# A change to a kernel

A Trainium2 kernel in raw Bass. Each change is traced through the code before it is run; then its result is given, and at the end why.

## The inputs

From the reference program:

~~~python
kernel_name = 'mk_adaln_d1_jaxref_r4_f0587b'
_drawn_inputs = setup_inputs
def setup_inputs(seed: int=0):
    np.random.seed(seed)
    _w = jnp.asarray
    def _L0_attn_setup():
        import jax, jax.numpy as jnp
        import numpy as np
        B, S, E, H, P = (2, 512, 256, 16, 512)
        HD = E // H
        key = jax.random.key(seed)
        ks = jax.random.split(key, 10)
        std = E ** (-0.5)
        x = jax.random.normal(ks[0], (B, S, E), jnp.float32)
        Wq = jax.random.normal(ks[1], (E, E), jnp.float32) * std
        Wk = jax.random.normal(ks[2], (E, E), jnp.float32) * std
        Wv = jax.random.normal(ks[3], (E, E), jnp.float32) * std
        Wo = jax.random.normal(ks[4], (E, E), jnp.float32) * std
        rel_key = jax.random.normal(ks[5], (P, HD), jnp.float32) * 0.02
        z = jnp.zeros((E,), jnp.float32)
        return {'x': x, 'Wq': Wq, 'bq': z, 'Wk': Wk, 'bk': z, 'Wv': Wv, 'bv': z, 'Wo': Wo, 'bo': z, 'rel_key': rel_key}
    _L0_attn_in = _L0_attn_setup()
    def _L0_ffn_setup():
        import jax, jax.numpy as jnp
        import numpy as np
        B, S, D, O, E, K = (2, 512, 256, 256, 8, 2)
        key = jax.random.key(seed)
        ks = jax.random.split(key, 6)
        def w(k, shape, fan_in):
            return jax.random.normal(k, shape, jnp.float32) * fan_in ** (-0.5)
        return {'x': jax.random.normal(ks[0], (B, S, D), jnp.float32), 'gate_w': w(ks[1], (E, D), D), 'gate_b': jnp.zeros((E,), jnp.float32), 'w1': w(ks[2], (E, D, O), D), 'b1': jnp.zeros((E, O), jnp.float32), 'w2': w(ks[3], (E, O, O), O), 'b2': jnp.zeros((E, O), jnp.float32), 'w3': w(ks[4], (E, O, O), O), 'b3': jnp.zeros((E, O), jnp.float32)}
    _L0_ffn_in = _L0_ffn_setup()
    _L0_c = _w((lambda *s: np.random.randn(*s).astype(np.float32) * 0.05)(4, 256))
    _L0_wmod = _w((lambda *s: np.random.randn(*s).astype(np.float32) * 0.05)(256, 6 * 256) * 256 ** (-0.5))
    _d = {'L0_attn_x': _L0_attn_in['x'], 'L0_attn_Wq': _L0_attn_in['Wq'], 'L0_attn_bq': _L0_attn_in['bq'], 'L0_attn_Wk': _L0_attn_in['Wk'], 'L0_attn_bk': _L0_attn_in['bk'], 'L0_attn_Wv': _L0_attn_in['Wv'], 'L0_attn_bv': _L0_attn_in['bv'], 'L0_attn_Wo': _L0_attn_in['Wo'], 'L0_attn_bo': _L0_attn_in['bo'], 'L0_attn_rel_key': _L0_attn_in['rel_key'], 'L0_ffn_gate_w': _L0_ffn_in['gate_w'], 'L0_ffn_gate_b': _L0_ffn_in['gate_b'], 'L0_ffn_w1': _L0_ffn_in['w1'], 'L0_ffn_b1': _L0_ffn_in['b1'], 'L0_ffn_w2': _L0_ffn_in['w2'], 'L0_ffn_b2': _L0_ffn_in['b2'], 'L0_ffn_w3': _L0_ffn_in['w3'], 'L0_ffn_b3': _L0_ffn_in['b3'], 'L0_c': _L0_c, 'L0_wmod': _L0_wmod}
    _x0 = _d['L0_attn_x']
    _d['L0_attn_x'] = jax.random.normal(jax.random.fold_in(jax.random.key(seed), 1), (4, 2048, 256), dtype=_x0.dtype)
    del _x0
    return _d
def setup_inputs(seed=0):
    import zlib
    import numpy as np
    out = dict(_drawn_inputs(seed))
    spreads = {'L0_attn_bq': (0.0, 2.0),
     'L0_attn_bk': (0.0, 2.0),
     'L0_attn_bv': (0.0, 0.305),
     'L0_attn_bo': (0.0, 0.323),
     'L0_ffn_gate_b': (0.0, 0.611),
     'L0_ffn_b1': (0.0, 2.0),
     'L0_ffn_b2': (0.0, 2.0),
     'L0_ffn_b3': (0.0, 0.8)}
    factors = {'L0_attn_rel_key': 53.731, 'L0_ffn_w1': 2.689}
    for name, (base, spread) in spreads.items():
        noise = np.random.default_rng([zlib.crc32(name.encode()), seed]).standard_normal(out[name].shape)
        drawn = base * np.exp(spread * noise) if base else spread * noise
        out[name] = jnp.asarray(drawn.astype(out[name].dtype))
    for name, factor in factors.items():
        out[name] = (out[name] * factor).astype(out[name].dtype)
    return out
~~~

## The kernel

This version passes the check below. Parts that the changes do not touch are left out, as marked.

~~~python
from contextlib import ExitStack
import concourse.bass as bass
from concourse import mybir
ALU = mybir.AluOpType
ACT = mybir.ActivationFunctionType
AX = mybir.AxisListType
F32 = mybir.dt.float32
F16 = mybir.dt.float16
U32 = mybir.dt.uint32
B, S, E = 4, 2048, 256
H, D, W = 16, 16, 512
P = 128
# ... lines 13 to 15 left out
CH = 512
CPB = S // CH
NX = 8
# ... lines 19 to 25 left out
NJ = W // P + 1
# ... lines 27 to 31 left out
SLOTS, HQ, XQ = 4, P // 2, P // 4
NG = HQ // G
VN = D + 1
QS_IN, QE_IN = 8 * 16, 8 * G * 16
class PhaseMemory:
# ... lines 37 to 44 left out
    def sb(self, name, shape, dt=F32):
        return self.ctx.enter_context(self.nc.sbuf_tensor(f"{self.tag}_{name}", shape, dt))
    def ps(self, name, shape):
        return self.ctx.enter_context(self.nc.psum_tensor(f"{self.tag}_{name}", shape, F32))
    def sem(self, name):
        self.taken.append(self.nc.alloc_semaphore(name=f"{self.tag}_{name}"))
        return self.taken[-1]
    def sems(self, name, n):
        return [self.sem(f"{name}{i}") for i in range(n)]
class ForAttention:
    def __init__(self, a):
        self.kn = a.sb("kn", [P, NB, H, P], F16)
        self.vn = a.sb("vn", [P, NB, H, VN])
        self.qs = a.sb("qs", [P, SLOTS, H, HQ], F16)
        self.qe = a.sb("qe", [P, 2, 2, H, HQ], F16)
        self.qx = a.sb("qx", [P, SLOTS, 2, NG, H, G], F16)
        self.spread = a.sem("spread")
        self.kv_in, self.qs_in, self.qe_in = a.sems("kv_in", NB), a.sems("qs_in", SLOTS), a.sems("qe_in", 2)
class ForProjection:
    def __init__(self, a):
# ... lines 65 to 67 left out
        self.x = a.sb("x", [P, 2, CH // P, E])
        self.weights, self.biases, self.x_first = a.sem("weights"), a.sem("biases"), a.sems("x_first", 2)
# ... lines 70 to 78 left out
def load_queries(sp, io, att, n):
    s = n % SLOTS
    for half in range(2):
        for u in range(2):
            for r, rows in ((D, 2 * D), (0, D)):
                sp.dma_start(att.qs[64 * half + r:64 * half + r + rows, s, u * HH:(u + 1) * HH, :],
                             io["s_q"][n, u, 0:rows, :, half * HQ:(half + 1) * HQ]).then_inc(att.qs_in[s], 16)
def load_groups(sp, io, att, n):
    for half in range(2):
        for part in range(2):
            for u in range(2):
                for i in range(G):
                    row = 64 * half + i * D
                    sp.dma_start(att.qe[row:row + D, n % 2, part, u * HH:(u + 1) * HH, :],
                                 io["s_q"][n, u, part * D:(part + 1) * D, :, half * HQ:(half + 1) * HQ]).then_inc(att.qe_in[n % 2], 16)
# ... lines 94 to 98 left out
def phase_modulation(nc, io, keep, prj, att):
    with PhaseMemory(nc, "mod") as a:
# ... lines 101 to 112 left out
        relh = a.sb("relh", [D, RELW], F16)
        rell = a.sb("rell", [D, RELW], F16)
        tick = a.sb("tick", [P, B])
        pm = a.ps("pm", [P, 12, B])
        pg = [a.ps(f"pg{i}", [P, 2, E]) for i in range(4)]
        loaded, wloaded = a.sem("loaded"), a.sem("wloaded")
        pool_step, act_exp, dve_step = a.sem("pool_step"), a.sem("act_exp"), a.sem("dve_step")
        silu_ready, mod_ready, gate_ready = a.sem("silu_ready"), a.sem("mod_ready"), a.sem("gate_ready")
        gate_taken, rows_ready = a.sem("gate_taken"), a.sem("rows_ready")
        rel_ready, table_out, table_in = a.sem("rel_ready"), a.sem("table_out"), a.sem("table_in")
        with nc.Block() as block:
            @block.sync
            def _(sp):
# ... lines 126 to 128 left out
                xv = io["x"].rearrange("b (c j p) e -> (b c) p j e", j=CH // P, p=P)
# ... lines 130 to 147 left out
            def _(pool):
# ... lines 149 to 167 left out
                for half in range(2):
# ... lines 169 to 174 left out
                    link(pool.affine_select(out=keep["later"][rows], in_=keep["later"][rows], compare_op=ALU.is_ge, fill=0.0, base=-1 - HQ * half,
                                            pattern=[[-XQ, 2], [1, P]], channel_multiplier=-1))
                    link(pool.affine_select(out=keep["equal"][rows], in_=keep["equal"][rows], compare_op=ALU.is_equal, fill=0.0, base=0,
                                            pattern=[[0, H], [1, XQ]], channel_multiplier=-1))
# ... lines 179 to 184 left out
            def _(act):
# ... lines 186 to 188 left out
            def _(dve):
# ... lines 190 to 206 left out
                dve.tensor_copy(keep["shift_a"][:, :, :], pm[:, 0:2, :])
                dve.tensor_scalar(keep["scale_a"][:, :, :], pm[:, 2:4, :], 1.0, None, ALU.add)
# ... lines 209 to 226 left out
            def _(pe):
                pe.wait_ge(silu_ready, 1)
                pe.wait_ge(wloaded, 16)
                for n in range(12):
                    for eh in range(EH):
                        last = pe.matmul(pm[:, n, :], wmod[:, eh, n * P:(n + 1) * P], silu[:, eh, :],
                                         start=(eh == 0), stop=(eh == EH - 1))
                last.then_inc(mod_ready, 1)
                for pair, taken, ready in (((2, 5), None, gate_ready), ((3, 4), gate_taken, rows_ready)):
                    for b in range(B):
                        if taken:
                            pe.wait_ge(taken, b + 1)
                        for k, kind in enumerate(pair):
                            for eh in range(EH):
                                last = pe.matmul(pg[b][:, k, :], silu_b[:, eh, b, :],
                                                 wmod[:, eh, kind * E:(kind + 1) * E],
                                                 start=(eh == 0), stop=(eh == EH - 1))
                        last.then_inc(ready, 1)
def inverse_root(dve, out, sd, ve, t1, t2, step, n):
    dve.reciprocal(t1, sd).then_inc(step, 1)
    dve.wait_ge(step, n + 1)
    dve.tensor_tensor(t2, t1, ve, ALU.mult).then_inc(step, 1)
    dve.wait_ge(step, n + 2)
    dve.scalar_tensor_tensor(out=t2, in0=t2, scalar=-0.5, in1=t1, op0=ALU.mult, op1=ALU.mult).then_inc(step, 1)
    dve.wait_ge(step, n + 3)
    dve.scalar_tensor_tensor(out=out, in0=t2, scalar=1.5, in1=t1, op0=ALU.add, op1=ALU.mult).then_inc(step, 1)
    dve.wait_ge(step, n + 4)
def phase_project(nc, io, keep, memory, prj, att):
    with memory as a:
        JT = CH // P
# ... lines 257 to 263 left out
        hf, hs = a.sb("hf", [P, 2, EH, CH]), a.sb("hs", [P, 2, 2, EH, CH], F16)
        ws = a.sb("ws", [P, 3, 2, EH, E], F16)
        qf = a.sb("qf", [P, 4, CH])
        hi = a.sb("hi", [P, 4, CH], F16)
        lo = a.sb("lo", [P, 4, CH], F16)
        vx = att.vn[:, NB - JT:NB]
        tp = [a.ps(f"tp{i}", [P, CH]) for i in range(EH)]
        qp = [a.ps(f"qp{i}", [P, CH]) for i in range(4)]
# ... lines 272 to 274 left out
        ln_step, once = a.sem("ln_step"), a.sem("once")
        w_hi, w_split = a.sem("w_hi"), a.sem("w_split")
# ... lines 277 to 288 left out
        with nc.Block() as block:
            @block.gpsimd
            def _(pool):
# ... lines 292 to 321 left out
            def _(dve):
# ... lines 323 to 347 left out
                def values(it):
                    for n in range(2):
                        dve.wait_ge(vp_done[n], it + 1)
                        if it:
                            dve.wait_ge(vx_out[n], it * 16)
                        for j in range(2):
                            last = dve.tensor_tensor(vx[:, 2 * n + j, :, 0:D],
                                                     vp[n][:, j, :].rearrange("p (h d) -> p h d", d=D),
                                                     bv[:, :].rearrange("p (h d) -> p h d", d=D), ALU.add)
                        last.then_inc(vx_done[n], 1)
                dve.wait_ge(biases, 64)
                dve.tensor_tensor(bkr[:, :], bk[:, :], r0[:, :], ALU.add).then_inc(once, 1)
                for n, w in enumerate((wq, wk, wv)):
# ... lines 361 to 364 left out
                for it in range(NK):
                    if it + 2 < NK:
                        norm(it + 2)
                    values(it)
            @block.scalar
            def _(act):
# ... lines 371 to 374 left out
                def modulate(it):
# ... lines 376 to 385 left out
                    act.activation(hs[:, s, 0], hf[:, s], ACT.Copy).then_inc(h_hi[s], 1)
                def split(it, n):
# ... lines 388 to 394 left out
                    act.activation(hi[:, n, :], qf[:, n, :], ACT.Copy).then_inc(hi_done[n], 1)
                act.wait_ge(weights, 48)
                for n, w in enumerate((wq, wk, wv)):
                    act.activation(ws[:, n, 0], w[:, :, :], ACT.Copy).then_inc(w_hi, 1)
# ... lines 399 to 410 left out
            def _(pe):
# ... lines 412 to 449 left out
            def _(sp):
                for it in range(NK):
                    for n in range(4):
                        for part, (buf, done, out) in enumerate(((hi, hi_done, hi_out), (lo, lo_done, lo_out))):
# ... lines 454 to 480 left out
def phase_attention(nc, io, keep, memory, first):
    AHEAD, NBUF, JT = 2, 3, 4
# ... lines 483 to 485 left out
    near = lambda i, j: i - j < NJ
    pairs_before = lambda n: n // NB * (NB * (NB + 1) // 2) + n % NB * (n % NB + 1) // 2
    last_pair = lambda n: pairs_before(n + 1) - 1
    def key_order(i):
        js = list(reversed(range(i + 1)))
        close, distant = [j for j in js if near(i, j)], [j for j in js if not near(i, j)]
        mixed = [j for pair in zip(close, distant) for j in pair]
        return mixed + close[len(distant):] + distant[len(close):]
    def max_steps(n):
        i, out = n % NB, []
        js = key_order(i)
        for at, j in enumerate(js):
            other = at and near(i, js[at - 1]) != near(i, j)
            out += [("near" if near(i, j) else "far", n, j, x, None if at == 0 else x + 1 if other else 4) for x in range(4)]
# ... lines 500 to 502 left out
    def token_steps(n, first):
        out = []
        if 0 <= n - 1 < NBLK:
            out += [(max(share, first + step), (kind, n - 1))
                    for share, step, kind in ((0.15, 0.03, "norm"), (0.35, 0.1, "back"), (0.5, 0.17, "out"))]
# ... lines 508 to 515 left out
    place_time = lambda i, j, part: 1.1 if part == 2 else 1.1 if near(i, j) else 0.25
    step_time = {"near": 0.32, "far": 0.13, "turn": 0.44, "rows": 0.12, "norm": 0.44, "back": 0.22, "out": 0.43,
                 "turn_h": 0.22, "logit": 0.9, "count": 0.3}
    plan, number, turning = {}, 0, []
    for n in range(-AHEAD, NBLK + TAIL):
# ... lines 521 to 524 left out
        tokens = token_steps(n, sum(places[:3]) / sum(places) if 0 <= n < NBLK else 0)
        late = turn_steps(n + AHEAD) if maxima and (n + 1) % NB == 0 else []
        end = 0.4 if late else 1.0
        line = [((at - s[3] % 2 + 0.5) / len(maxima) * end, 0, at, s) for at, s in enumerate(maxima)]
        line += [((at + 0.7) / 5.5 * 0.45, 1, at, s) for at, s in enumerate(turning)]
        line += [(share, 3, at, s) for at, (share, s) in enumerate(tokens)]
        line += [(0.5 + 0.05 * at if n > 0 else 2 + at, 2, at, s) for at, s in enumerate(late)]
        plan[n], numbers = [], ([], [], [])
        now, place = places[0], 0
        for share, kind, at, s in sorted(line, key=lambda s: s[:3]):
            while place + 1 < len(places) and (now < share * total or s[0] == "norm" and place < 2):
                place += 1
                now += places[place]
            now += step_time[s[0]]
            behind = None
            if kind < 3:
                behind = numbers[kind][-s[4]] if s[4] else None
                numbers[kind].append(number)
            plan[n].append((number, behind, s[:4] if kind < 3 else s, place))
            number += 1
        turning = [] if late or not maxima else turn_steps(n + AHEAD)
    last_max = {}
    for steps in plan.values():
        for m, _, s, _ in steps:
# ... lines 549 to 554 stand in the diff
        for n in range(-AHEAD, NBLK + TAIL):
            step(n)
            for place in range(3 * (n % NB + 1) if 0 <= n < NBLK else 1):
                j, part = place // 3, place % 3
                if 0 <= n < NBLK:
                    k = pairs_before(n) + j
                    if part < 2:
                        score(n, j, k, part)
                    elif j:
                        weigh(n, j - 1, k - 1)
                    elif n:
                        weigh(n - 1, (n - 1) % NB, k - 1)
                elif n == NBLK:
                    weigh(n - 1, (n - 1) % NB, pairs_before(n) - 1)
                for number, behind, s, at in plan[n]:
                    if at == place:
                        bank(number, behind, *s)
    with memory as a:
        kn, vn, qs, qe, qx = first.kn, first.vn, first.qs, first.qe, first.qx
        kx = a.sb("kx", [P, AHEAD, H, P], F16)
        nought = a.sb("nought", [P, P], F16)
        pt = a.sb("pt", [P, 2, H, P])
# ... lines 577 to 582 stand in the diff
        before, ones = a.sb("before", [P, P]), a.sb("ones", [P, P])
        x = a.sb("x", [P, 4, E])
        rs, at, aT = a.sb("rs", [P, H]), a.sb("at", [P, E]), a.sb("aT", [P, EH, P])
        stats, mv = a.sb("stats", [P, 6]), a.sb("mv", [P, 2])
        tick, ve, r0, r1, halfway = (a.sb(n, [P, 1]) for n in ("tick", "ve", "r0", "r1", "halfway"))
        rstd, shift = a.sb("rstd", [P, 1]), a.sb("shift", [P, 1])
        h = a.sb("h", [P, RING, E])
        hT = a.sb("hT", [P, EH, JT, P])
        lg, sh, ex, o1, o2, place = (a.sb(n, [P, JT, NX]) for n in ("lg", "sh", "ex", "o1", "o2", "place"))
        both, so_far = a.sb("both", [P, JT, NX]), a.sb("so_far", [P, JT + 1, NX])
        top, topf = a.sb("top", [P, JT, 8]), a.sb("topf", [P, JT, 8])
        topi = a.sb("topi", [P, JT, 8], U32)
        sums, rsum = a.sb("sums", [P, JT]), a.sb("rsum", [P, JT])
        ps = [a.ps(f"ps{t}", [P, 2, CH]) for t in range(2)]
        po = a.ps("po", [P, 4, P])
        pm = [a.ps(f"pm{n}", [P, CH]) for n in range(NBUF)]
        kv_in, qs_in, qe_in, spread = first.kv_in, first.qs_in, first.qe_in, first.spread
        made, cleared, weights, kx_in = a.sem("filled"), a.sem("cleared"), a.sem("weights"), a.sem("kx_in")
        m_out, m_in = a.sem("m_out"), a.sems("m_in", 2)
        s_full, p_done, pair_done = a.sems("s_full", 2), a.sems("p_done", 2), a.sems("pair_done", 2)
        bank_full, bank_done, on_done = a.sem("bank_full"), a.sem("bank_done"), a.sem("on_done")
        x_in, x1_done, x1_out, xb_done = a.sems("x_in", 4), a.sem("x1_done"), a.sems("x1_out", 4), a.sem("xb_done")
        wo_in, wog_done, token_step, var_done, root_step, ln_done, h_step = (
            a.sem(n) for n in ("wo_in", "wog_done", "token_step", "var_done", "root_step", "ln_done", "h_step"))
# ... lines 607 to 618 stand in the diff
                load_k = lambda dst, n, done: load_keys(sp, io, dst, n, done)
                load_kv = lambda b, j: load_keys_values(sp, io, first, b, j)
                load_qs = lambda n: load_queries(sp, io, first, n)
                load_qe = lambda n: load_groups(sp, io, first, n)
                xv = io["x"].rearrange("b (n p) e -> (b n) p e", p=P)
                x1v = io["s_x"].rearrange("(n p) e -> n p e", p=P)
                def load_x(n):
                    if n >= 4:
                        sp.wait_ge(x1_out[n % 4], n // 4 * 16)
                        sp.wait_ge(h_step, (n - 4) * 3 + 1)
                    sp.dma_start(x[:, n % 4], xv[n]).then_inc(x_in[n % 4], 16)
                def store_x1(n):
                    sp.wait_ge(x1_done, n + 1)
                    sp.dma_start(x1v[n], x[:, n % 4]).then_inc(x1_out[n % 4], 16)
                def load_wo(b):
                    if b >= 2:
                        sp.wait_ge(x1_done, (b - 1) * NB)
                    sp.dma_start(wog[:, b % 2], io["wo"].rearrange("(k p) n -> p k n", p=P)).then_inc(wo_in, 16)
                    sp.dma_start(gbo[:, b % 2, :], io["bo"].partition_broadcast(P)).then_inc(wo_in, 16)
                def step(n):
                    if n == -AHEAD:
                        load_qe(2)
                        load_qe(3)
                        load_wo(0)
# ... lines 643 to 672 left out
                order(step=step)
# ... lines 674 to 676 left out
            def _(pool):
# ... lines 678 to 721 left out
                def bank(number, behind, kind, n, *_):
                    if kind == "rows":
                        s, u = n % SLOTS, n % 2
                        pool.wait_ge(bank_done, number + 1)
                        pool.dma_start(io["s_m"][n], mrow[:, u, :]).then_inc(m_out, 16)
                        pool.wait_ge(m_out, (n + 1) * 16)
                        for e in range(2):
                            pool.dma_start(qs[64 * e + KM:64 * e + KM + 1, s],
                                           io["s_m"][n:n + 1, :, e * HQ:(e + 1) * HQ]).then_inc(m_in[u], 16)
                    if kind == "out":
                        normalise(n)
                    if kind == "norm" and n >= RING - 1:
                        scatter(n + 1 - RING)
                    if kind == "turn_h" and n >= NBLK - 2:
                        scatter(n + 3 - RING)
                def step(n):
# ... lines 738 to 747 left out
                        pool.memset(kx[:, :, :, :], -1.0).then_inc(cleared, 1)
                    if 0 <= n < NBLK:
                        if n + SLOTS - 1 < NBLK:
                            if n:
                                pair_over(pool, last_pair(n - 1))
                            expand(n + SLOTS - 1)
                        if n % NB == 0:
                            batch_weights(n // NB)
                        add_bias(n)
                order(bank=bank, step=step)
                for n in range(NBLK - JT - 1, NBLK):
                    scatter(n)
                for u in range(2):
                    pool.wait_ge(h_out[u], NBLK // 2 * 2 * 16)
            @block.vector
            def _(dve):
                for f in range(HALVES):
                    for e in range(NX):
                        dve.memset(keep["taken"][:, f, e:e + 1], float(f * PART + e * REGION))
                wide = lambda t: t.unsqueeze(2).broadcast_to([P, JT, NX])
                iota = keep["iota8"][:, :].unsqueeze(1).broadcast_to([P, JT, NX])
                links = [0]
                def link(ins):
                    links[0] += 1
# ... lines 772 to 787 stand in the diff
                                                     op0=ALU.max, op1=ALU.min).then_inc(bank_done, 1)
                        else:
                            dve.wait_ge(bank_done, behind + 1)
                            dve.tensor_tensor(held, got, held, ALU.max).then_inc(bank_done, 1)
                    if kind == "turn":
                        dve.reduce_max(mx[:, n % 2, 4 * r:4 * r + 4], full[:, :].rearrange("p (h k) -> p h k", k=P), AX.X).then_inc(bank_done, 1)
                    if kind == "rows":
                        if n >= 2:
                            dve.wait_ge(m_in[n % 2], n // 2 * 32)
                        dve.tensor_copy(mrow[:, n % 2, :], full[0:H, 0:P]).then_inc(bank_done, 1)
                    if kind == "norm":
                        heads = full[:, :].rearrange("p (h r) -> p h r", r=2 * D)
                        link(dve.reciprocal(rs[:, :], heads[:, :, D]))
                        dve.tensor_tensor(at[:, :].rearrange("p (h d) -> p h d", d=D), heads[:, :, 0:D],
                                          rs[:, :].unsqueeze(2).broadcast_to([P, H, D]), ALU.mult).then_inc(bank_done, 1)
                    if kind == "back":
                        dve.tensor_copy(aT[:, :, :].rearrange("p k t -> p (k t)"), full[:, 0:E]).then_inc(bank_done, 1)
                    if kind == "out":
                        s = n % 4
                        dve.wait_ge(xb_done, n + 1)
                        dve.tensor_tensor(x[:, s], full[:, 0:E], x[:, s], ALU.add).then_inc(bank_done, 1)
                        dve.wait_ge(bank_done, number + 1)
                        dve.memset(tick[:, :], 0.0).then_inc(x1_done, 1)
                        link(dve.bn_stats(stats[:, :], x[:, s]))
# ... lines 812 to 815 left out
                    if kind == "turn_h":
                        dve.tensor_copy(hT[:, :, n % JT, :], full[:, 0:E].rearrange("p (k t) -> p k t", t=P)).then_inc(bank_done, 1)
                    if kind == "logit":
                        dve.wait_ge(weights, NW)
                        dve.tensor_tensor(lg[:, :, :], full[:, 0:JT * NX].rearrange("p (j n) -> p j n", n=NX),
                                          gbias[:, :].unsqueeze(1).broadcast_to([P, JT, NX]), ALU.add).then_inc(bank_done, 1)
                        dve.wait_ge(bank_done, number + 1)
# ... lines 823 to 833 left out
                    if kind == "count":
# ... lines 835 to 837 left out
                        for t in range(JT):
                            link(dve.tensor_tensor(so_far[:, t + 1, :], so_far[:, t, :], full[:, (JT + t) * NX:(JT + t + 1) * NX], ALU.add))
                        dve.tensor_copy(taken, so_far[:, JT, :])
                        dve.tensor_tensor(place[:, :, :], full[:, 0:JT * NX].rearrange("p (j n) -> p j n", n=NX), so_far[:, 0:JT, :],
                                          ALU.add).then_inc(bank_done, 1)
                        dve.wait_ge(bank_done, number + 1)
# ... lines 844 to 849 left out
                        link(dve.reduce_sum(sums[:, :], ex[:, :, :], AX.X))
                        link(dve.reciprocal(rsum[:, :], sums[:, :]))
                        link(dve.tensor_tensor(keep["probs"][:, blocks, :], ex[:, :, 0:2], rsum[:, :].unsqueeze(2).broadcast_to([P, JT, 2]), ALU.mult))
                def weigh(n, j, k):
                    if j < n % NB:
                        return
                    pair_over(dve, k)
                    if n:
                        dve.wait_ge(bank_full, number_of[("norm", n - 1)] + 1)
                    dve.tensor_copy(on[:, :, :], po[:, :, :]).then_inc(on_done, 1)
                order(bank=bank, weigh=weigh)
            @block.scalar
            def _(act):
                def score(n, j, k, t):
                    act.wait_ge(s_full[t], k + 1)
                    if k >= 2:
                        pair_over(act, k - 2)
                    if near(n % NB, j):
                        act.activation(pt[:, k % 2].rearrange("p h (e x c) -> p x e h c", e=2, x=2)[:, t],
                                       ps[t][:, :, :].rearrange("p e (h c) -> p e h c", c=XQ), ACT.Exp, scale=SCALE).then_inc(p_done[t], 1)
                    else:
                        act.activation(pt[:, k % 2, t * HH:(t + 1) * HH].rearrange("p h (e c) -> p e h c", e=2),
                                       ps[t][:, :, :].rearrange("p e (h c) -> p e h c", c=HQ), ACT.Exp, scale=SCALE).then_inc(p_done[t], 1)
                def step(n):
# ... lines 874 to 880 stand in the diff
                pe.matmul(po[:, :, :].rearrange("p c t -> p (c t)"), nought[:, :], keep["equal"][:, :, :].rearrange("p h c -> p (h c)"),
                          start=True, stop=True)
                def near_scores(banks, keys, n, j, t, exact):
                    s, last, diagonal = n % SLOTS, [None, None], exact and n % NB == j
                    groups = [b.rearrange("p (h g i) -> p h g i", h=H, i=G) for b in banks]
                    for h in range(H):
                        for e in range(2):
                            rows = slice(64 * e, 64 * e + KM + exact)
                            pe.matmul(banks[e][:, h * XQ:(h + 1) * XQ], keys[rows, h, :], qs[rows, s, h, t * XQ:(t + 1) * XQ],
                                      start=(h == 0), stop=False, skip_group_check=True)
                    if diagonal:
                        for e in range(2):
                            rows = slice(64 * e, 64 * e + 64)
                            pe.matmul(banks[e], keep["later"][rows, t], keep["equal"][rows].rearrange("p h c -> p (h c)"),
                                      start=False, stop=False, skip_group_check=True)
                    products = ((0, 0), (1, 0), (0, 1)) if exact else ((0, 0),)
                    for g in range(XQ // G):
                        for table, part in products:
                            for e in range(2):
                                rows = slice(64 * e, 64 * e + 64)
                                y = REL0 + 1 - G - (n % NB - j) * P - (e * HQ + t * XQ + G * g)
                                last[e] = pe.matmul(groups[e][:, :, g], keep["table"][rows, table, y:y + P],
                                                    qx[rows, s, part, t * (XQ // G) + g], start=False,
                                                    stop=(g == XQ // G - 1 and table == 0 and part == exact), skip_group_check=True)
                    return last
                def far_scores(banks, n, j, t, exact):
                    s, last = n % SLOTS, [None, None]
                    for h in range(HH):
                        for e in range(2):
                            rows, head = slice(64 * e, 64 * e + KM + exact), HH * t + h
                            last[e] = pe.matmul(banks[e][:, h * HQ:(h + 1) * HQ], kn[rows, j, head, :], qs[rows, s, head, :],
                                                start=True, stop=True, skip_group_check=True)
                    return last
                def bank(number, behind, kind, n, j=0, r=0):
                    full = pm[number % NBUF]
                    b, i = divmod(n, NB)
# ... lines 917 to 924 stand in the diff
                        if j == i and r == 0:
                            pe.wait_ge(qs_in[n % SLOTS], (n // SLOTS + 1) * QS_IN)
                            pe.wait_ge(spread, n + 1)
                        if early and r == 0 and j == i:
                            pe.wait_ge(kx_in, b * AHEAD * 64)
                        elif not early and r == 0 and (j == i or i == AHEAD):
                            pe.wait_ge(kv_in[j], b * 80 + 80)
                        first_half, last = near_scores(banks, kx[:, j] if early else kn[:, j], n, j, r // 2, 0)
                        first_half.then_inc(bank_full, 1)
                    if kind == "far":
                        first_half, last = far_scores(banks, n, j, r // 2, 0)
                        first_half.then_inc(bank_full, 1)
                    if kind == "turn":
                        if r == 0:
                            pe.wait_ge(bank_done, last_max[n] + 1)
                        for g in range(4):
                            last = pe.matmul(full[:, g * P:(g + 1) * P], acc[:, n % 2, 4 * r + g, :], keep["ident_h"][:, :],
                                             start=True, stop=True, skip_group_check=True)
                    if kind == "rows":
                        pe.wait_ge(bank_done, behind + 1)
                        last = pe.transpose(full[0:H, 0:P], mx[:, n % 2, :], keep["ident"][:, :])
                    if kind == "norm":
                        pe.wait_ge(on_done, n + 1)
                        for c in range(4):
                            last = pe.transpose(full[:, c * P:(c + 1) * P], on[:, c, :], keep["ident"][:, :])
                    if kind == "back":
                        pe.wait_ge(bank_done, number_of[("norm", n)] + 1)
                        for k in range(EH):
                            last = pe.transpose(full[:, k * P:(k + 1) * P], at[:, k * P:(k + 1) * P], keep["ident"][:, :])
                    if kind == "out":
                        pe.wait_ge(wog_done, n // NB + 1)
                        pe.wait_ge(bank_done, number_of[("back", n)] + 1)
                        for k in range(EH):
                            last = pe.matmul(full[:, 0:E], aT[:, k, :], wog[:, n // NB % 2, k, :], start=(k == 0), stop=(k == EH - 1))
                    if kind == "turn_h":
                        pe.wait_ge(h_step, n * 3 + 3)
                        for k in range(EH):
                            last = pe.transpose(full[:, k * P:(k + 1) * P], h[:, n % RING, k * P:(k + 1) * P], keep["ident"][:, :])
                    if kind == "logit":
                        pe.wait_ge(weights, NW)
                        pe.wait_ge(bank_done, number_of[("turn_h", n * JT + JT - 1)] + 1)
                        for t in range(JT):
                            for k in range(EH):
                                last = pe.matmul(full[:, t * NX:(t + 1) * NX], hT[:, k, t, :], gw[:, k, :], start=(k == 0), stop=(k == EH - 1),
                                                 skip_group_check=True)
                    if kind == "count":
                        pe.wait_ge(both_done, n + 1)
                        for half, what in ((0, before), (1, ones)):
                            last = pe.matmul(full[:, half * JT * NX:(half + 1) * JT * NX], what[:, :], both[:, :, :].rearrange("p j n -> p (j n)"),
                                             start=True, stop=True, skip_group_check=True)
                    last.then_inc(bank_full, 1)
                def score(n, j, k, t):
# ... lines 977 to 984 left out
                    if near(i, j):
                        _, last = near_scores(banks, kn[:, j], n, j, t, 1)
                    else:
                        _, last = far_scores(banks, n, j, t, 1)
# ... lines 989 to 999 left out
                order(score=score, weigh=weigh, bank=bank)
def phase_moe(nc, io, keep):
    JT = CH // P
    NC, NBLK, ROWS = B * CPB, B * NB, B * S // HALVES
    NH = 2 * ROWS // TL + NX - 1
# ... lines 1005 to 1007 left out
    TMAX = ROWS // TL
    NW, SLOTS = 4, 8
    FETCH, LAG = NH + 4, 2
    with PhaseMemory(nc, "moe") as a:
# ... lines 1012 to 1014 left out
        w_s = a.sb("w_s", [P, NX, 3, 2, EH, E], F16)
# ... lines 1016 to 1018 left out
        steps, fits = a.sb("steps", [P, NX, TMAX]), a.sb("fits", [P, NX, TMAX])
        tiles, starts, moved, more = a.sb("tiles", [P, NX]), a.sb("starts", [P, NX + 1]), a.sb("moved", [P, NX]), a.sb("more", [P, NX])
        number, begun = a.sb("number", [1, NH, NX + 1]), a.sb("begun", [1, NH, NX + 1])
# ... lines 1022 to 1025 left out
        xT_s = a.sb("xT_s", [P, 2, 2, EH, TL], F16)
        h1_f, h2_f = a.sb("h1_f", [P, 2, EH, TL]), a.sb("h2_f", [P, 2, EH, TL])
        h1_s, h2_s = (a.sb(n, [P, 2, 2, EH, TL], F16) for n in ("h1_s", "h2_s"))
        y = a.sb("y", [P, 2, 2, E])
        bank = [a.ps(f"bank{i}", [P, CH]) for i in range(8)]
# ... lines 1031 to 1033 left out
        got = space[:, 0:SLOTS * 2 * E].rearrange("p (s k e) -> p s k e", s=SLOTS, k=2)
        h = space[:, SLOTS * 2 * E:(SLOTS + 2) * 2 * E].rearrange("p (s e) -> p s e", e=E)
        weights, made = a.sem("weights"), a.sem("made")
        w_in, w_hi, w_split = a.sems("w_in", NW), a.sem("w_hi"), a.sem("w_split")
        ends_done, tab_step, tab_done, back_done, zero_out = a.sem("ends_done"), a.sem("tab_step"), a.sem("tab_done"), a.sem("back_done"), a.sem("zero_out")
        xs_in, y_out = a.sems("xs_in", 4), a.sems("y_out", 2)
        xT_full, xT_hi, xT_done = a.sem("xT_full"), a.sem("xT_hi"), a.sem("xT_done")
        p1_full, h1_hi, h1_f_done, h1_done = (a.sem(n) for n in ("p1_full", "h1_hi", "h1_f_done", "h1_done"))
        p2_full, h2_hi, h2_f_done, h2_done = (a.sem(n) for n in ("p2_full", "h2_hi", "h2_f_done", "h2_done"))
        p3_full, y_done = a.sem("p3_full"), a.sem("y_done")
        got_in, x_in = a.sems("got_in", SLOTS), a.sems("x_in", NC)
        first_done, summed, gated, out_done = (a.sem(n) for n in ("first_done", "summed", "gated", "out_done"))
        out_sent = a.sem("out_sent")
        with nc.Block() as block:
            @block.sync
            def _(sp):
                ov = io["out"].rearrange("b (n p) e -> (b n) p e", p=P)
                xv = io["s_x"].rearrange("(c j p) e -> c p j e", j=JT, p=P)
                def load_weights(e):
                    if e >= NW:
                        sp.wait_ge(w_split, e - NW + 1)
                    for i, name in enumerate(("w1", "w2", "w3")):
# ... lines 1056 to 1109 left out
            def _(pool):
# ... lines 1111 to 1114 left out
                pool.iota(steps[:, :, :], pattern=[[0, NX], [TL, TMAX]], base=0, channel_multiplier=0,
                          allow_small_or_imprecise_dtypes=True)
                pool.iota(number[:, :, :], pattern=[[1, NH], [0, NX + 1]], base=0, channel_multiplier=0,
                          allow_small_or_imprecise_dtypes=True).then_inc(made, 1)
                def fetch(n):
# ... lines 1120 to 1126 left out
                    for k in range(2):
                        pool.indirect_dma_start(got[:, n % SLOTS, k, :], None, io[f"s_y{n // HB}"][:, :],
# ... lines 1129 to 1139 left out
            def _(dve):
# ... lines 1141 to 1150 left out
                def tables(f):
                    mine = slice(f * NH, (f + 1) * NH)
                    then(dve.tensor_tensor(tiles[:, :], keep["taken"][:, f, :], regions[:, f, :], ALU.subtract))
                    then(dve.tensor_tensor(fits[:, :, :], tiles[:, :].unsqueeze(2).broadcast_to([P, NX, TMAX]), steps[:, :, :], ALU.is_gt))
# ... lines 1155 to 1160 left out
                    then(dve.tensor_tensor(begun[:, :, :], number[:, :, :], first, ALU.is_ge))
# ... lines 1162 to 1164 left out
                    then(dve.tensor_tensor(since[:, :], number[:, :, 0], since[:, :], ALU.subtract))
# ... lines 1166 to 1188 left out
                def combine(n):
# ... lines 1190 to 1193 left out
                    dve.scalar_tensor_tensor(out=h[:, n % 4, :], in0=got[:, s, 1, :], scalar=keep["probs"][:, n, 1:2],
                                             in1=got[:, s, 0, :], op0=ALU.mult, op1=ALU.add).then_inc(summed, 1)
# ... lines 1196 to 1206 left out
                def low_input(t):
# ... lines 1208 to 1210 left out
                    dve.tensor_tensor(xT_s[:, t % 2, 1].rearrange("p k n -> p (k n)"), bank[t % 2][:, :],
                                      xT_s[:, t % 2, 0].rearrange("p k n -> p (k n)"), ALU.subtract).then_inc(xT_done, 1)
                low_input(0)
                for t in range(NT + 2):
                    k = t - 1
                    if 0 <= k < NT:
# ... lines 1217 to 1221 left out
                        for eh in range(EH):
                            last = dve.tensor_scalar(h2_f[:, k % 2, eh, :], halves(bank[4 + k % 2])[:, eh], b2[:, bass.ds(expert[k], 1), eh],
# ... lines 1224 to 1234 left out
                    if 0 <= k < NT:
# ... lines 1236 to 1238 left out
                        dve.tensor_tensor(y[:, k % 2], halves(bank[6 + k % 2]), b3[:, bass.ds(expert.pop(k), 1), :].broadcast_to([P, 2, E]),
# ... lines 1240 to 1252 left out
            def _(act):
                def split_weights(e):
                    act.wait_ge(w_in[e % NW], (e // NW + 1) * 5 * 16)
                    act.activation(w_s[:, e, :, 0], w_f[:, e % NW], ACT.Copy).then_inc(w_hi, 1)
# ... lines 1257 to 1259 left out
                def split_input(t):
# ... lines 1261 to 1263 left out
                    act.activation(xT_s[:, t % 2, 0].rearrange("p k n -> p (k n)"), bank[t % 2][:, :], ACT.Copy).then_inc(xT_hi, 1)
                def first(n):
                    s = n % SLOTS
                    act.wait_ge(got_in[s], (n // SLOTS + 1) * 2 * 16)
                    act.activation(got[:, s, 0, :], got[:, s, 0, :], ACT.Copy, scale=keep["probs"][:, n, 0:1]).then_inc(first_done, 1)
                split_input(0)
                for t in range(NT + 1):
# ... lines 1271 to 1274 left out
                    if t < NT:
# ... lines 1276 to 1279 left out
                        for eh in range(EH):
                            last = act.activation(h1_f[:, t % 2, eh, :], halves(bank[2 + t % 2])[:, eh], ACT.Relu, bias=b1[:, bass.ds(expert, 1), eh])
# ... lines 1282 to 1285 left out
                        act.activation(h1_s[:, t % 2, 0], h1_f[:, t % 2], ACT.Copy).then_inc(h1_hi, 1)
                    k = t - 1
                    if k >= 0:
# ... lines 1289 to 1291 left out
                        act.activation(h2_s[:, k % 2, 0], h2_f[:, k % 2], ACT.Copy).then_inc(h2_hi, 1)
# ... lines 1293 to 1299 left out
            def _(pe):
# ... lines 1301 to 1303 left out
                def turn(t):
# ... lines 1305 to 1307 left out
                    for k in range(EH):
                        for j in range(2):
                            last = pe.transpose(bank[t % 2][:, k * TL + j * P:k * TL + (j + 1) * P], xs[:, t % 4, j, k * P:(k + 1) * P], keep["ident"][:, :])
                    last.then_inc(xT_full, 1)
                def layer(t, i, src, dst, full):
                    for eh in range(EH):
                        for n, (pw, part) in enumerate(PARTS):
# ... lines 1315 to 1317 left out
                    last.then_inc(full, 1)
                turn(0)
                for t in range(NT + 2):
# ... lines 1321 to 1326 left out
                    if t < NT:
# ... lines 1328 to 1331 left out
                        layer(t, 0, xT_s[:, t % 2], bank[2 + t % 2], p1_full)
                    k = t - 1
                    if 0 <= k < NT:
# ... lines 1335 to 1337 left out
                        layer(k, 1, h1_s[:, k % 2], bank[4 + k % 2], p2_full)
                    k = t - 2
                    if 0 <= k < NT:
# ... lines 1341 to 1343 left out
                        for j in range(2):
                            for n, (part, pw) in enumerate(PARTS):
                                for q in range(EH):
                                    last = pe.matmul(halves(bank[6 + k % 2])[:, j], h2_s[:, k % 2, part, q, j * P:(j + 1) * P],
# ... lines 1348 to 1351 left out
SCRATCH = {
    "s_rel": ([2, D, RELW], F16),
    "s_q": ([B * NB, 2, 2 * D, HH, P], F16),
    "s_k": ([B * NB, 2, 2 * D, HH, P], F16),
    "s_v": ([B * NB, P, H, VN], F32),
    "s_m": ([B * NB, H, P], F16),
# ... lines 1358 to 1362 left out
KEEP = {
    "ident": ([P, P], F32), "ident_h": ([P, P], F16), "iota8": ([P, NX], F32), "mask_i": ([P, G], F16),
    "table": ([P, 2, TABW], F16), "later": ([P, 2, P], F16), "equal": ([P, H, XQ], F16), "bound": ([P, P], F16),
# ... lines 1366 to 1380 left out
def kernel(**inputs):
# ... lines 1382 to 1402 left out
    for name, v in laid.items():
        v = _np.ascontiguousarray(v)
        arrays[f"in_{name}"] = v
        io[name] = nc.dram_tensor(f"in_{name}", v.shape, _mybir.dt.from_np(v.dtype), kind="ExternalInput").ap()
    io["out"] = nc.dram_tensor("out_0", (B, S, E), _mybir.dt.from_np(_np.dtype("float32")), kind="ExternalOutput").ap()
# ... lines 1408 to 1410 left out
~~~

## The check

Each version is built for the chip and then run in the instruction-level simulator with its race detector on. The run must end, and the outputs must be finite and agree with the reference within bounds. A version can fail by a data race, a semaphore race, a deadlock, NaN or inf, wrong values, a read of memory that it has not written, or a refusal by the build. The simulator fills memory that was never written with NaN and refuses most reads of bytes that still belong to an earlier tile. The race detector takes semaphore waits and drains, with what follows from them, as order. Queue order serves between TensorE's matmuls and transposes, except in the row-tile case below; on another engine it does not order a compute instruction's write after an earlier compute instruction's read, whatever the distance. It also counts as data races, when nothing orders them, two engines on one PSUM bank and 32-partition quadrant, reads included; two matmuls from different row tiles of one tiling mode into one bank and quadrant; and two Pool instructions in which different Q7 cores both read or both write the same 16 partitions, the cores being counted from each operand's start partition. A wait on an engine's compute instruction covers its earlier compute instructions. Most reads of SBUF or PSUM bytes last written under another tensor's name are refused, padding included.

## Change 1, to the kernel above

~~~diff
--- before.py
+++ after.py
@@ -549,6 +549,9 @@
             if s[0] in ("near", "far"):
                 last_max[s[1]] = m
     number_of = {s: m for steps in plan.values() for m, _, s, _ in steps}
+    by_copy = lambda kind, r: kind in ("near", "far") and (r == 3 or r == 1 and kind == "near")
+    copies = [m for steps in plan.values() for m, _, s, _ in steps if by_copy(s[0], s[3] if len(s) > 3 else 0)]
+    copy_of = {m: c for c, m in enumerate(copies)}
     def order(score=None, weigh=None, bank=None, step=None):
         skip = lambda *a: None
         score, weigh, bank, step = (f or skip for f in (score, weigh, bank, step))
@@ -577,6 +580,7 @@
         acc = a.sb("acc", [P, 2, H, P], F16)
         mx = a.sb("mx", [P, 2, H])
         mrow = a.sb("mrow", [H, 2, P], F16)
+        cp = a.sb("cp", [P, 2, CH], F16)
         on = a.sb("on", [P, 4, P])
         wog, gbo = a.sb("wog", [P, 2, EH, E]), a.sb("gbo", [P, 2, E])
         gw, gbias = a.sb("gw", [P, EH, NX]), a.sb("gbias", [P, NX])
@@ -607,12 +611,16 @@
         sh_done, ex_done, both_done, row_done = (
             a.sem(n) for n in ("sh_done", "ex_done", "both_done", "row_done"))
         h_out = a.sems("h_out", 2)
+        copied = a.sem("copied")
         NW = 3 * 16
         def pair_over(eng, k):
             eng.wait_ge(pair_done[k % 2], k // 2 + 1)
         def bank_free(eng, number):
-            if number >= NBUF:
-                eng.wait_ge(bank_done, number - NBUF + 1)
+            last = number - NBUF
+            if last in copy_of:
+                eng.wait_ge(copied, copy_of[last] + 1)
+            elif last >= 0:
+                eng.wait_ge(bank_done, last + 1)
         with nc.Block() as block:
             @block.sync
             def _(sp):
@@ -772,16 +780,20 @@
                     ins.then_inc(token_step, 1)
                     dve.wait_ge(token_step, links[0])
                 def bank(number, behind, kind, n, j=0, r=0):
-                    full = pm[number % NBUF]
-                    dve.wait_ge(bank_full, number + 1)
+                    full = pm[number % NBUF][:, :]
+                    if number in copy_of:
+                        dve.wait_ge(copied, copy_of[number] + 1)
+                        full = cp[:, copy_of[number] % 2]
+                    else:
+                        dve.wait_ge(bank_full, number + 1)
                     if kind in ("near", "far"):
                         if kind == "near":
                             first_query = r % 2 * HQ + r // 2 * XQ
                             held = acc[:, n % 2, :, first_query:first_query + XQ]
-                            got = full[:, :].rearrange("p (h c) -> p h c", c=XQ)
+                            got = full.rearrange("p (h c) -> p h c", c=XQ)
                         else:
                             held = acc[:, n % 2, r // 2 * HH:(r // 2 + 1) * HH, r % 2 * HQ:(r % 2 + 1) * HQ]
-                            got = full[:, :].rearrange("p (h c) -> p h c", c=HQ)
+                            got = full.rearrange("p (h c) -> p h c", c=HQ)
                         if behind is None:
                             dve.scalar_tensor_tensor(out=held, in0=got, scalar=LOWEST,
                                                      in1=keep["bound"][:, first_query:first_query + XQ].unsqueeze(1).broadcast_to([P, H, XQ]),
@@ -874,7 +886,14 @@
                     if n >= 4 and (n - 4) % JT == JT - 1:
                         act.wait_ge(sh_done, (n - 4) // JT + 1)
                         act.activation(ex[:, :, :], sh[:, :, :], ACT.Exp).then_inc(ex_done, 1)
-                order(score=score, step=step)
+                def bank(number, behind, kind, n, *_):
+                    if number in copy_of:
+                        c = copy_of[number]
+                        act.wait_ge(bank_full, number + 1)
+                        if c >= 2:
+                            act.wait_ge(bank_done, copies[c - 2] + 1)
+                        act.activation(cp[:, c % 2], pm[number % NBUF][:, :], ACT.Copy).then_inc(copied, 1)
+                order(score=score, bank=bank, step=step)
             @block.tensor
             def _(pe):
                 pe.wait_ge(made, 2)
@@ -917,8 +936,9 @@
                     pair = kind in ("near", "far")
                     if pair and r % 2:
                         return
-                    bank_free(pe, number + pair)
+                    bank_free(pe, number)
                     if pair:
+                        bank_free(pe, number + 1)
                         banks = [full[:, :], pm[(number + 1) % NBUF][:, :]]
                     if kind == "near":
                         early = b > 0 and i < AHEAD
~~~

### Trace

1. Hunks in order.
 - Planning: `by_copy`, `copies` and `copy_of` pick near steps with r = 1 or 3 and far steps with r = 3, and rank them by number.
 - SBUF: `cp` [P, 2, 512] F16, 2048 bytes per partition.
 - Semaphore `copied`; `bank_free` waits on `copied` or on `bank_done`, according to who last read that `pm` bank.
 - Vector `bank`: copied numbers wait on `copied` and read `cp` instead of `pm`.
 - Scalar: new `bank` that copies `pm[number % 3]` to `cp[:, c % 2]`, passed to `order`.
 - Tensor `bank`: one `bank_free(pe, number + pair)` becomes one wait per bank of the pair.

2. Ranks. `plan` is filled in ascending n and each list in ascending `number`, so `copies` ascends. For kind < 3 the tuple is `s[:4]`, so `s[3]` is r; shorter tuples get 0. Precedence gives "r == 3, or r == 1 and near", restricted to the two kinds. Token kinds never enter.

3. Are the numbers of a pair adjacent and in one place? The sort share is `(at - s[3] % 2 + 0.5) / len(maxima) * end`. `max_steps` emits four r values per j, so `at` and r have equal parity: at = 0 and 1 both give 0.5, at = 2 and 3 both 2.5. Kind 0 sorts first on a tie, and `at` orders the two. The place loop tests `now < share * total`; after the first of the pair `now` has only grown, so the second stays in that place. The tensor engine issues both halves at the even r, and the scalar copy of the odd one falls in the same place.

4. Bank reuse, PSUM. Take a near group at numbers 0 to 3 with nothing between: 0 direct, 1 copied, 2 direct, 3 copied, banks 0, 1, 2, 0. The pair (2, 3) runs `bank_free(pe, 2)`, last = -1, no wait, and `bank_free(pe, 3)`, last = 0, `bank_done >= 1`. A next pair (4, 5) waits for last = 1, `copied >= 1`, and last = 2, `bank_done >= 3`. Each bank is thus waited on through the engine that really read it. For far r = 1 the reader is still the Vector engine, and `copy_of` lacks it. Two engines on one bank: the scalar read of number m needs `bank_full >= m + 1`, the matmul into it needed the release of m - 3, and m + 3 needs `copied`. `ps` takes 4 banks, `po` 1, `pm` 3, so each `pm` is one whole bank. No conflict.

5. Does anything else lean on the stronger old wait? It ordered Vector work up to number - 2 before the pair. Tensor reads of Vector results carry their own: turn `bank_done >= last_max[n] + 1`, rows `behind + 1`, norm `on_done`, back and out through `number_of`, logit the last `turn_h`, count `both_done`. Lines 977 to 984 and 989 to 999 of score and weigh are left out; how `po` is guarded there cannot be read.

6. `cp` double buffer. Copy c = 0 and 1 write slots 0 and 1 freely. c = 2 waits `bank_done >= copies[0] + 1`. Is that value reached only after the Vector read of `cp` slot 0? Each kind adds exactly one to `bank_done`, on one engine in number order, so yes. Middle, c = 101: slot 1, waits for copies[99]. Last: same rule. The Vector read waits `copied >= c + 1`, incremented by the copy itself. Neither semaphore has a second incrementing engine, so no other increment can meet the waits.

7. Vector write after tensor read of `acc`. When block n + 2 overwrites `acc[:, n % 2]`, the turn matmuls of n must be over. The direct steps wait `bank_full`; the copied ones wait `copied`, which follows `bank_full >= number + 1` on the scalar engine. The order carries over. The max into held `acc` still waits `behind + 1`.

8. Are all of `cp`'s bytes written and all of the source? Near heads write h * 32 over 16 heads, 512 columns; far writes 8 * 64 = 512. The copy is the full 512 wide, under the name `cp`.

9. Rounding. `acc` is F16 already; rounding is monotone, so rounding before max equals rounding after. First steps do max with LOWEST and min with `bound`; LOWEST's definition is not printed, but rounding the input first changes nothing if it and `bound` are F16 values, and at most one rounding otherwise. Query and key biases of spread 2 over 16 dimensions give scores in the hundreds at most, far below F16's range.

10. Operand rules. A scalar read of fp32 PSUM with an F16 SBUF output is ordinary. Vector inputs `cp`, `bound` and `acc` all start at partition 0, so no quadrant difference. `full` is now an access pattern; `full[0:H, 0:P]`, `full[:, :]` and `full.rearrange` all still index two dimensions.

11. Deadlock: the scalar queue now also carries copies. Its `score` at a place waits `s_full`, issued by the tensor engine before that place's banks, and `pair_done` of k - 2, weighed at pair k - 1, part 2, so earlier. A copy waits on its own bank_full, then on a Vector step two copies back. Vector work before that needs earlier banks, earlier scores and Pool transfers. No backward edge there.

12. The remaining scalar wait is in `step`: `act.wait_ge(sh_done, (n - 4) // JT + 1)`. The hunk shows this step entire. At n = 7 it blocks until chunk 0's logit step has run on Vector. Should that logit lie in plan[7], copies of plan[7] ahead of it would never run. Output of token 3 is in plan[4], since "out" is placed for n - 1, and turn and logit follow; lines 508 to 515 hide where. The passing code already could not hold it past place 2 of plan[7], because scores would stall, and token steps there start after the first three places. plan[6] or earlier fits. In the tail there are no maxima to copy.

13. Space: the visible large tensors (`kn` 65536, `vn` 17408, `qx` and `pt` 16384 each, and the rest) reach roughly 175 KB of about 208 KiB usable, so 2 KiB more should fit, though some sizes are hidden. One more semaphore is minor.

14. Weighing: the riskiest new access is the scalar overwrite of `cp`, closed by `act.wait_ge(bank_done, copies[c - 2] + 1)`, with the bank's reuse closed by `eng.wait_ge(copied, copy_of[last] + 1)`. The leftover doubt is the hidden logit placement and a deadlock through it. The forecast is a pass.

Verdict before the run: it passes the check (chance of passing: 84 in 100).

### Result

The version passed the check. It also gave the right result on a Trainium2 chip.

## Why change 1 passed

A near version failed with a data race:

~~~text
PsumBankConflict: PSUM bank conflict (core 0): PE WRITE(att_pm1) and the earlier DVE READ(att_pm1) both use PSUM bank 6, partitions 0-31, and nothing orders them: the earlier instruction is DVE instruction #412 and engine PE is only synchronized with DVE instructions through #411.
[cut]
~~~

From that version to this one:

~~~diff
--- before.py
+++ after.py
@@ -937,6 +937,7 @@
                     if pair and r % 2:
                         return
-                    bank_free(pe, number + pair)
+                    bank_free(pe, number)
                     if pair:
+                        bank_free(pe, number + 1)
                         banks = [full[:, :], pm[(number + 1) % NBUF][:, :]]
                     if kind == "near":
~~~

The risk is reuse of `pm` banks by a pair of matmul groups. The old single wait `bank_free(pe, number + pair)` tested only number - 2. With all readers on the Vector engine, `bank_done` in step order covered number - 3 as well.

Now number - 2 may be a scalar copy, and then `bank_free` waits on `copied` alone. That says nothing about a Vector read of number - 3. The pattern arises when one single step stands between a pair and the next pair: with Vector read 0, copy 1, single 2 and pair (3, 4), the wait for 1 is on `copied`, while 3 reuses bank 0 of the three, which Vector read as 0. (These numbers illustrate; they are not from the run.)

The passing lines wait `bank_free(pe, number)` and `bank_free(pe, number + 1)`, one per bank, through the engine that read it. The near version, whose one call for a pair was `bank_free(pe, number + 1)` in effect and so left out the first bank's own wait, gave a write of `att_pm1` against DVE #412 with PE synchronized only through #411, which fits; the exact step pair is likely, not printed.

The deciding rule, two engines on one PSUM bank and quadrant, comes from the check and the message. The Trainium skill's PSUM page says such collisions raise a hardware error; the near version on a chip is not run.

The trace in hindsight. The forecast was right. Step 4 decided it: each bank is "waited on through the engine that really read it". Its sample pairs (2, 3) and (4, 5) would also hold under the single old wait, since `bank_done >= 3` covers the earlier steps; the mixed case, a Vector read at number - 3 with a copy at number - 2, was not worked out. Step 5 on score and weigh, step 12 on the placing of logit and step 13 on space rested on left-out lines, and step 9's score size was an estimate. The pass settles, for this build and these inputs, the doubts over deadlock, space and F16 range.

To carry over. When some readers of a rotating PSUM ring move to another engine with its own semaphore, check that a producer filling two banks at once waits for the actual reader of each bank, since one wait no longer covers the earlier bank.
